# A change to a kernel

A Trainium2 kernel in raw Bass. Each change is traced through the code before it is run; then its result is given, and at the end why.

## The inputs

From the reference program:

~~~python
kernel_name = 'mk_dlrm_tower_d1_rec_r8_18ee69'
~~~

The reference program's inputs, by name, type and shape:

~~~text
dense_ctx: float32 [1024, 16]
ids: int32 [1024, 39]
tbl_0: float32 [12500, 16]
tbl_1: float32 [1250, 16]
tbl_2: float32 [12500, 16]
tbl_3: float32 [12500, 16]
tbl_4: float32 [12500, 16]
tbl_5: float32 [125000, 16]
tbl_6: float32 [1250, 16]
tbl_7: float32 [1250, 16]
tbl_8: float32 [1000, 16]
tbl_9: float32 [1000, 16]
tbl_10: float32 [12500, 16]
tbl_11: float32 [1250, 16]
tbl_12: float32 [1250, 16]
tbl_13: float32 [12500, 16]
tbl_14: float32 [12500, 16]
tbl_15: float32 [12500, 16]
tbl_16: float32 [12500, 16]
tbl_17: float32 [125000, 16]
tbl_18: float32 [125000, 16]
tbl_19: float32 [1000, 16]
tbl_20: float32 [1000, 16]
tbl_21: float32 [1250, 16]
tbl_22: float32 [1000, 16]
tbl_23: float32 [1000, 16]
tbl_24: float32 [12500, 16]
tbl_25: float32 [12500, 16]
tbl_26: float32 [125000, 16]
tbl_27: float32 [1250, 16]
tbl_28: float32 [12500, 16]
tbl_29: float32 [1250, 16]
tbl_30: float32 [1250, 16]
tbl_31: float32 [1250, 16]
tbl_32: float32 [125000, 16]
tbl_33: float32 [125000, 16]
tbl_34: float32 [12500, 16]
tbl_35: float32 [12500, 16]
tbl_36: float32 [125000, 16]
tbl_37: float32 [125000, 16]
tbl_38: float32 [12500, 16]
W_top1: float32 [400, 512]
b_top1: float32 [512]
W_top2: float32 [512, 256]
b_top2: float32 [256]
W_top3: float32 [256, 1]
L0_rec_f0: float32 [1521, 128]
L0_rec_f1: float32 [4992, 128]
L0_rec_f2: float32 [4992, 128]
~~~

## The kernel

This version passes the check below.

~~~python
import concourse.bass as bass
from concourse import mybir
from contextlib import ExitStack
F32 = mybir.dt.float32
F32R = mybir.dt.float32r
I32 = mybir.dt.int32
ALU = mybir.AluOpType
ACT = mybir.ActivationFunctionType
AX = mybir.AxisListType
BATCH = 1024
FIELDS = 39
DIM = 16
CROSS = 128
DENSE = 16
HID1 = 512
HID2 = 256
DENSE3 = 64 + DENSE
TILE_B = 128
TILES = BATCH // TILE_B
TILE_COLS = TILE_B * DIM
GROUP_COLS = 512
GROUPS = TILE_COLS // GROUP_COLS
ROWS = 128
SLOTS = TILE_COLS // ROWS
SLOTS_G = SLOTS // GROUPS
SLOT_B = ROWS // DIM
SHIFTS = (FIELDS + 1) // 2
PER_TILE = 3
PAIR_TILES = -(-SHIFTS // PER_TILE)
PAIR_ROWS = PER_TILE * FIELDS
TURNED_ROWS = PAIR_ROWS + PAIR_TILES - 1
SHIFT_DMAS = PER_TILE + PAIR_TILES - 1
UNITS = -(-FIELDS // 4)
RING = 5
VECTOR_UNITS = (2, 5, 8)
SCALAR_UNITS = tuple(u for u in range(UNITS) if u not in VECTOR_UNITS)
ORDER = (*range(1, PAIR_TILES), 0)
DIRECT = 4
SPLIT = PAIR_TILES - DIRECT
PRODUCTS_AT = {
    1: {(0, 0): (0, 1), (0, 2): (2,), (0, 3): (3,), (0, 4): (4, 5), (1, 0): (6,)},
    2: {(4, 2): (0,), (4, 4): (1,), (5, 0): (2,), (5, 2): (3,), (5, 3): (4,), (5, 4): (5,), (6, 0): (6,)},
    3: {(8, 2): (0,), (8, 4): (1, 2), (9, 0): (3,), (9, 2): (4,), (9, 3): (5,), (9, 4): (6,)},
    0: {(13, 2): (0, 1), (13, 3): (2,), (13, 4): (3, 4), (14, 0): (5,), (14, 2): (6,)}}
HIGH_AT = {
    1: {(1, 0): (4,), (1, 1): (5,), (1, 4): (6,)},
    2: {(6, 0): (4,), (6, 3): (5,), (6, 6): (6,)},
    3: {(10, 0): (4,), (10, 3): (5,), (10, 6): (6,)},
    0: {(14, 1): (4,), (14, 3): (5,), (14, 6): (6,)}}
LOW_AT = {
    1: {(1, 0): (4,), (1, 1): (5,), (1, 3): (6,)},
    2: {(6, 1): (4,), (6, 2): (5,), (6, 4): (6,)},
    3: {(10, 1): (4,), (10, 2): (5,), (10, 4): (6,)},
    0: {(14, 2): (4,), (14, 3): (5,), (14, 4): (6,)}}
FIRST_LAYER_AT = {
    1: {(0, 5): (0,), (0, 7): (1,), (0, 9): (2,), (1, 1): (3,), (1, 6): (4,), (1, 8): (5,), (2, 0): (6,)},
    2: {(4, 9): (0,), (5, 2): (1,), (5, 6): (2,), (6, 0): (3,), (6, 7): (4,), (7, 0): (5,), (7, 3): (6,)},
    3: {(8, 9): (0,), (9, 2): (1,), (9, 6): (2,), (10, 0): (3,), (10, 8): (4,), (11, 0): (5,), (11, 3): (6,)},
    0: {(13, 8): (0,), (14, 1): (1,), (14, 3): (2,), (14, 5): (3,), (14, 8): (4,), (15, 1): (5,), (15, 3): (6,)}}
HIGH_X1_AT = {1: (2, 3), 2: (7, 4), 3: (11, 4), 0: (15, 4)}
LOW_X1_AT = {1: (2, 2), 2: (7, 2), 3: (11, 2), 0: (15, 2)}
SUM_X1_AT = {1: (2, 4), 2: (7, 4), 3: (11, 4), 0: (15, 4)}
TURN_X0R_AT = {1: (0, 5), 2: (4, 6), 3: (8, 5), 0: (12, 7)}
COPY_X0R_AT = {1: (0, 6), 2: (4, 7), 3: (8, 6), 0: (12, 7)}
TURN_EMB_AT = ((10, 6), (11, 1), (11, 5), (11, 9))
COPY_X0T_AT = ((10, 7), (11, 1), (11, 6), (11, 9))
GRAM_AT = {i: ((i + 2) % SLOTS, 3) for i in range(SLOTS)} | {1: (4, 4), 2: (4, 8)}
COPY_GRAM_AT = {i: ((i + 2) % SLOTS, 6) for i in range(SLOTS)} | {0: (4, 1), 1: (4, 6), 2: (4, 9)}
THIRD_LAYER_FROM = (1, 8)
COPY_S3_AT = (3, 4)
X2_RING = 4
PLACE = {0: 0, 1: 4, 6: 8, 2: 12, 5: 16, 8: 20, 9: 24, 3: 27, 4: 31, 7: 35}
KEPT = 27
HEAD = 12
FOLDS = ((4, 27, 0, 8), (7, 35, 8, 4))
def unit_fields(u):
    return 4 * u, min(4 * u + 4, FIELDS)
def pair_rows(k):
    return len(range(k, SHIFTS, PAIR_TILES)) * FIELDS
def cin_tower(nc, ids, tables, ident, block_mask, w0a, w0b, w1, w2, dense_t, wt1, wt1d, bt1, wt2, bt2, wt3, out):
    with ExitStack() as ctx:
        def sb(name, shape, dt=F32):
            return ctx.enter_context(nc.sbuf_tensor(name, shape, dt))
        def bank(name):
            return ctx.enter_context(nc.psum_tensor(name, [128, 512], F32))
        def sem(name):
            return ctx.enter_context(nc.semaphore(name))
        eye = sb("eye", [128, 128])
        mask = sb("mask", [128, SLOT_B])
        W0h = sb("W0h", [PAIR_ROWS, SPLIT, CROSS], F32R)
        W0l = sb("W0l", [PAIR_ROWS, SPLIT, CROSS], F32R)
        W0 = sb("W0", [PAIR_ROWS, DIRECT, CROSS])
        W1h = sb("W1h", [128, FIELDS * CROSS], F32R)
        W1l = sb("W1l", [128, FIELDS * CROSS], F32R)
        W2 = sb("W2", [128, FIELDS, CROSS])
        BT1 = sb("BT1", [128, HID1 // 128])
        BT2 = sb("BT2", [128, HID2 // 128])
        WT3 = sb("WT3", [128, HID2 // 128])
        idx = sb("idx", [128, FIELDS], I32)
        emb = sb("emb", [128, TURNED_ROWS * DIM])
        x0T = sb("x0T", [128, TILE_COLS])
        pairs_h = sb("pairs_h", [128, SPLIT, GROUP_COLS], F32R)
        pairs_l = sb("pairs_l", [128, SPLIT, GROUP_COLS], F32R)
        x0r = sb("x0r", [128, 2, SLOTS_G, FIELDS + 1])
        x1h = sb("x1h", [128, 2, GROUP_COLS], F32R)
        x1l = sb("x1l", [128, 2, GROUP_COLS], F32R)
        scaled = sb("scaled", [128, 2, FIELDS, CROSS])
        x2 = sb("x2", [128, X2_RING, CROSS])
        spread = sb("spread", [128, X2_RING, FIELDS + 1, SLOT_B])
        gram = sb("gram", [128, FIELDS + 1, TILE_B])
        S = sb("S", [128, 3, BATCH])
        with nc.sbuf_tensor("shifted", [128, 2, PAIR_TILES, GROUP_COLS], F32) as shifted:
            pass
        WT1h = sb("WT1h", [128, 3, HID1], F32R)
        WT1l = sb("WT1l", [128, 3, HID1], F32R)
        WT2h = sb("WT2h", [128, 2, 2 * HID2], F32R)
        WT2l = sb("WT2l", [128, 2, 2 * HID2], F32R)
        dense3 = sb("dense3", [DENSE3, 2, BATCH // 2], F32R)
        WT1d3 = sb("WT1d3", [DENSE3, HID1], F32R)
        dense3_raw = x0T[0:DENSE3, 0:BATCH].rearrange("p (h c) -> p h c", h=2)
        WT1d3_raw = sb("WT1d3_raw", [DENSE3, HID1])
        WT1_raw = emb[:, 0:3 * HID1].rearrange("p (c n) -> p c n", c=3)
        WT2_raw = x0T[:, BATCH:2 * BATCH].rearrange("p (c n) -> p c n", c=2)
        Sh = (pairs_h[:], W1h[:, 0:3 * 512].rearrange("p (c n) -> p c n", c=3))
        Sl = (pairs_l[:], W1l[:, 0:3 * 512].rearrange("p (c n) -> p c n", c=3))
        hid1 = scaled[:, 0, 0:16, :].rearrange("p (k c) m -> p k (c m)", k=HID1 // 128)
        hid2 = scaled[:, 0, 16:24, :].rearrange("p (k c) m -> p k (c m)", k=HID2 // 128)
        hid1h = W1h[:, 3 * 512:3 * 512 + 2048].rearrange("p (k n) -> p k n", k=HID1 // 128)
        hid1l = W1l[:, 3 * 512:3 * 512 + 2048].rearrange("p (k n) -> p k n", k=HID1 // 128)
        y = x2[:, 0, 0:TILES]
        SPLITS = ([(Sh[0][:, c, :], Sl[0][:, c, :], S[:, c, 0:512]) for c in range(3)]
                  + [(WT1h[:, c, :], WT1l[:, c, :], WT1_raw[:, c, :]) for c in range(3)]
                  + [(WT1d3[:], WT1d3[64:64 + DENSE, :], WT1d3_raw[:])]
                  + [(dense3[:, h, :], dense3[32:32 + DENSE, h, :], dense3_raw[:, h, :]) for h in range(2)]
                  + [(WT2h[:, c, :], WT2l[:, c, :], WT2_raw[:, c, :]) for c in range(2)])
        LOWS = [(low, whole, high) for high, low, whole in SPLITS]
        LOWS[6] = (WT1d3[64:64 + DENSE, :], WT1d3_raw[64:64 + DENSE, :], WT1d3[64:64 + DENSE, :])
        for h in range(2):
            rows = slice(32, 32 + DENSE)
            LOWS[7 + h] = (dense3[rows, h, :], dense3_raw[rows, h, :], dense3[rows, h, :])
        SPLIT_HIGH_AT = [(i, u) for i in range(12, 16) for u in (1, 4, 7)][:len(SPLITS)]
        SPLIT_LOW_AT = [(i, step) for i in range(12, 16) for step in (2, 3, 4)][:len(SPLITS)]
        w0_a = shifted[0:PAIR_ROWS, 0, :, 0:CROSS]
        w0_b = shifted[0:PAIR_ROWS, 1, :, 0:CROSS]
        ring = [bank(f"ring{i}") for i in range(RING)]
        x1_ps = bank("x1_ps")
        misc_ps = bank("misc_ps")
        gram_ps = bank("gram_ps")
        weights_in = sem("weights_in")
        tower_in = sem("tower_in")
        w1_in = sem("w1_in")
        w1_high = sem("w1_high")
        w1_low = sem("w1_low")
        w0_summed = sem("w0_summed")
        w0_high = sem("w0_high")
        w0_low = sem("w0_low")
        ones_set = sem("ones_set")
        idx_in = sem("idx_in")
        gathered = sem("gathered")
        emb_copied = sem("emb_copied")
        emb_turned = sem("emb_turned")
        x0T_copied = sem("x0T_copied")
        shifted_in = [sem("shifted_in0"), sem("shifted_in1")]
        x0r_turned = sem("x0r_turned")
        x0r_copied = sem("x0r_copied")
        products_made = sem("products_made")
        highs_made = sem("highs_made")
        lows_made = sem("lows_made")
        pairs_used = sem("pairs_used")
        x1_high = sem("x1_high")
        x1_low = sem("x1_low")
        unit_made = sem("unit_made")
        scalar_scaled = sem("scalar_scaled")
        vector_scaled = sem("vector_scaled")
        x2_summed = sem("x2_summed")
        folded = sem("folded")
        spread_made = sem("spread_made")
        gram_made = sem("gram_made")
        gram_copied = sem("gram_copied")
        s3_made = sem("s3_made")
        s3_copied = sem("s3_copied")
        hid1_made = sem("hid1_made")
        hid1_copied = sem("hid1_copied")
        hid1_high = sem("hid1_high")
        hid1_low = sem("hid1_low")
        tower_high = sem("tower_high")
        tower_low = sem("tower_low")
        sums_high = sem("sums_high")
        sums_low = sem("sums_low")
        hid2_made = sem("hid2_made")
        hid2_copied = sem("hid2_copied")
        y_made = sem("y_made")
        y_copied = sem("y_copied")
        y_out = sem("y_out")
        NS = len(SCALAR_UNITS)
        NV = len(VECTOR_UNITS)
        def scaled_before(u, slot):
            if u in VECTOR_UNITS:
                return vector_scaled, slot * NV + VECTOR_UNITS.index(u) + 1
            return scalar_scaled, slot * NS + SCALAR_UNITS.index(u) + 1
        E = FIELDS * DIM
        copies = ((emb[:, E:2 * E], emb[:, 0:E]), (emb[:, 2 * E:3 * E], emb[:, 0:E]),
                  (emb[:, 3 * E:TURNED_ROWS * DIM], emb[:, 0:TURNED_ROWS * DIM - 3 * E]))
        def copy_x0T_round(r, bank):
            return (x0T[0:TURNED_ROWS, :].rearrange("f (b d) -> f d b", d=DIM)[:, 4 * r:4 * r + 4, :],
                    bank[0:TURNED_ROWS, :].rearrange("f (d b) -> f d b", d=4))
        def tiles(eng, body):
            body(0, True, 2)
            with eng.Fori(1, TILES - 2) as t:
                body(t, False, 2)
            body(TILES - 2, False, 1)
            body(TILES - 1, False, 0)
        block = ctx.enter_context(nc.Block())
        @block.sync
        def _(sp):
            sp.dma_start(eye[:], ident).then_inc(weights_in, 16)
            sp.dma_start(mask[:], block_mask).then_inc(weights_in, 16)
            sp.dma_start(w0_a, w0a).then_inc(weights_in, 16)
            sp.dma_start(w0_b, w0b).then_inc(weights_in, 16)
            sp.dma_start(W2[:], w1).then_inc(w1_in, 16)
            def shift_group(t, g):
                n = t * GROUPS + g
                p = g % 2
                if g == 0:
                    if isinstance(t, int) and t == 0:
                        sp.wait_ge(w0_low, 2)
                    sp.wait_ge(x0T_copied, (t + 1) * 4)
                elif not (isinstance(n, int) and n < 2):
                    sp.wait_ge(pairs_used, (n - 1) * PAIR_TILES)
                cols = slice(g * GROUP_COLS, (g + 1) * GROUP_COLS)
                for i in range(PER_TILE):
                    start = -PAIR_TILES * i % FIELDS
                    sp.dma_start(shifted[i * FIELDS:(i + 1) * FIELDS, p, 0, :], x0T[start:start + FIELDS, cols]
                                 ).then_inc(shifted_in[p], 16)
                for k in range(1, PAIR_TILES):
                    sp.dma_start(shifted[0:pair_rows(k), p, k, :], x0T[k:k + pair_rows(k), cols]
                                 ).then_inc(shifted_in[p], 16)
            def body(t, first, left):
                for g in range(GROUPS):
                    shift_group(t, g)
                    if first and g == 0:
                        sp.wait_ge(w1_low, 1)
                        sp.dma_start(W2[:], w2).then_inc(w1_in, 16)
            tiles(sp, body)
            sp.wait_ge(pairs_used, TILES * GROUPS * PAIR_TILES)
            for dst, src in ((WT1_raw, wt1), (WT1d3_raw[:], wt1d), (dense3_raw, dense_t), (WT2_raw, wt2),
                             (BT1[:], bt1), (BT2[:], bt2), (WT3[:], wt3)):
                sp.dma_start(dst, src).then_inc(tower_in, 16)
            sp.wait_ge(y_copied, 1)
            sp.dma_start(out, y).then_inc(y_out, 16)
            sp.wait_ge(y_out, 16)
        @block.gpsimd
        def _(pool):
            def load_idx(t):
                if not isinstance(t, int) or t > 0:
                    pool.wait_ge(gathered, t * FIELDS * 16)
                pool.dma_start(idx[:], ids[:, bass.ds(t, 1), :].rearrange("p t f -> p (t f)")
                               if not isinstance(t, int) else ids[:, t, :]).then_inc(idx_in, 16)
            def idx_loaded(t):
                pool.wait_ge(idx_in, (t + 1) * 16)
            def rows_gathered(t):
                pool.wait_ge(gathered, (t + 1) * FIELDS * 16)
            def gather(t, fields):
                for f in fields:
                    pool.indirect_dma_start(
                        emb[:, f * DIM:(f + 1) * DIM], None, tables[f],
                        bass.IndirectOffsetOnAxis(ap=idx[:, f:f + 1], axis=0)).then_inc(gathered, 16)
            def repeat(c):
                pool.tensor_copy(*copies[c]).then_inc(emb_copied, 1)
            def make_spread(t, i):
                slot = t * SLOTS + i
                g, j = divmod(i, SLOTS_G)
                if j == 0:
                    pool.wait_ge(x0r_copied, t * GROUPS + g + 1)
                if not isinstance(slot, int) or slot >= X2_RING:
                    pool.wait_ge(gram_made, slot - X2_RING + 1)
                pool.tensor_tensor(
                    spread[:, i % X2_RING, :, :],
                    x0r[:, g % 2, j, :].unsqueeze(2).to_broadcast([128, FIELDS + 1, SLOT_B]),
                    mask[:].unsqueeze(1).to_broadcast([128, FIELDS + 1, SLOT_B]),
                    ALU.mult).then_inc(spread_made, 1)
            def fold(t, i, n):
                unit, source, onto, k = FOLDS[n]
                slot = t * SLOTS + i
                pool.wait_ge(scalar_scaled, slot * NS + SCALAR_UNITS.index(unit) + 1)
                pool.tensor_tensor(scaled[:, i % 2, onto:onto + k, :], scaled[:, i % 2, onto:onto + k, :],
                                   scaled[:, i % 2, source:source + k, :], ALU.add).then_inc(folded, 1)
            load_idx(0)
            idx_loaded(0)
            gather(0, range(FIELDS))
            pool.wait_ge(emb_turned, 4)
            load_idx(1)
            idx_loaded(1)
            gather(1, range(HEAD))
            pool.wait_ge(weights_in, 64)
            pool.wait_ge(ones_set, 1)
            def body(t, first, left):
                for i in range(SLOTS):
                    if i == 9 and left:
                        rows_gathered(t + 1)
                    if i == 13 and left > 1:
                        idx_loaded(t + 2)
                    make_spread(t, i)
                    if i < 9 and left:
                        gather(t + 1, range(HEAD + 3 * i, HEAD + 3 * i + 3))
                    fold(t, i, 0)
                    if i == 9 and left:
                        repeat(0)
                    fold(t, i, 1)
                    if i == 9 and left:
                        repeat(1)
                        repeat(2)
                    if i == 12 and left > 1:
                        pool.wait_ge(emb_turned, (t + 2) * 4)
                        load_idx(t + 2)
                    if i >= 13 and left > 1:
                        gather(t + 2, range(4 * i - 52, 4 * i - 48))
            tiles(pool, body)
        @block.scalar
        def _(act):
            act.wait_ge(w0_summed, 1)
            nc.scalar.activation(W0h[:], w0_a[:, DIRECT:PAIR_TILES, :], ACT.Copy).then_inc(w0_high, 1)
            act.wait_ge(w1_in, 16)
            nc.scalar.activation(W1h[:], W2[:].rearrange("p f m -> p (f m)"), ACT.Copy).then_inc(w1_high, 1)
            def copy_x0T(t, rounds=range(4)):
                for r in rounds:
                    act.wait_ge(emb_turned, t * 4 + r + 1)
                    if r == 0:
                        act.wait_ge(products_made, t * GROUPS * PAIR_TILES)
                        act.wait_ge(shifted_in[1], t * (GROUPS // 2) * SHIFT_DMAS * 16)
                        act.wait_ge(x0r_turned, t * GROUPS)
                    nc.scalar.activation(*copy_x0T_round(r, misc_ps), ACT.Copy).then_inc(x0T_copied, 1)
            def copy_x0r(t, g):
                n = t * GROUPS + g
                act.wait_ge(x0r_turned, n + 1)
                if isinstance(n, int) and n < 2:
                    act.wait_ge(ones_set, 1)
                else:
                    act.wait_ge(vector_scaled, (n - 1) * SLOTS_G * NV)
                    act.wait_ge(spread_made, (n - 1) * SLOTS_G)
                nc.scalar.activation(x0r[:, g % 2, :, 0:FIELDS],
                                     misc_ps[:, 0:SLOTS_G * FIELDS].rearrange("p (j f) -> p j f", f=FIELDS),
                                     ACT.Copy).then_inc(x0r_copied, 1)
            def high_pairs(t, g, numbers):
                n = t * GROUPS + g
                for o in numbers:
                    rows = pair_rows(ORDER[o])
                    act.wait_ge(products_made, n * PAIR_TILES + o + 1)
                    if o == DIRECT and not (isinstance(n, int) and n == 0):
                        act.wait_ge(pairs_used, n * PAIR_TILES)
                    nc.scalar.activation(pairs_h[0:rows, o - DIRECT, :], shifted[0:rows, g % 2, ORDER[o], :],
                                         ACT.Copy).then_inc(highs_made, 1)
            def high_x1(t, g):
                n = t * GROUPS + g
                act.wait_ge(pairs_used, (n + 1) * PAIR_TILES)
                if not (isinstance(n, int) and n < 2):
                    act.wait_ge(unit_made, (n - 1) * SLOTS_G * UNITS)
                nc.scalar.activation(x1h[:, g % 2, :], x1_ps[:], ACT.Copy).then_inc(x1_high, 1)
            def scale_unit(t, i, u):
                slot = t * SLOTS + i
                g, j = divmod(i, SLOTS_G)
                a, b = unit_fields(u)
                act.wait_ge(unit_made, slot * UNITS + u + 1)
                for f in range(a, b):
                    last = nc.scalar.activation(scaled[:, i % 2, PLACE[u] + f - a, :],
                                                ring[u % RING][:, (f - a) * CROSS:(f - a + 1) * CROSS],
                                                ACT.Copy, scale=x0r[:, g % 2, j, f:f + 1])
                last.then_inc(scalar_scaled, 1)
            def copy_gram(t, i):
                slot = t * SLOTS + i
                act.wait_ge(gram_made, slot + 1)
                if i == 0 and not (isinstance(t, int) and t == 0):
                    act.wait_ge(s3_copied, 2 * t)
                nc.scalar.activation(gram[:, :, i * SLOT_B:(i + 1) * SLOT_B],
                                     gram_ps[:, 0:(FIELDS + 1) * SLOT_B].rearrange("p (f b) -> p f b", b=SLOT_B),
                                     ACT.Copy).then_inc(gram_copied, 1)
            act.wait_ge(gathered, FIELDS * 16)
            for c in (1, 2):
                nc.scalar.activation(*copies[c], ACT.Copy).then_inc(emb_copied, 1)
            for r in (0, 2):
                act.wait_ge(emb_turned, r + 1)
                nc.scalar.activation(*copy_x0T_round(r, ring[r]), ACT.Copy).then_inc(x0T_copied, 1)
            copy_x0r(0, 0)
            high_pairs(0, 0, range(DIRECT, PAIR_TILES))
            high_x1(0, 0)
            def body(t, first, left):
                for i in range(SLOTS):
                    g, j = divmod(i, SLOTS_G)
                    if j == 0:
                        act.wait_ge(x0r_copied, t * GROUPS + g + 1)
                    if not (first and i < 2):
                        act.wait_ge(x2_summed, (t * SLOTS + i - 1) * 2)
                    for u in SCALAR_UNITS:
                        scale_unit(t, i, u)
                        for slot, place in COPY_GRAM_AT.items():
                            if place == (i, u) and slot + 2 < SLOTS:
                                copy_gram(t, slot)
                            elif place == (i, u) and not first:
                                copy_gram(t - 1, slot)
                        for r, place in enumerate(COPY_X0T_AT):
                            if place == (i, u) and left:
                                copy_x0T(t + 1, [r])
                        for gn in range(GROUPS):
                            if gn == 0 and not left:
                                continue
                            tn = t if gn else t + 1
                            if COPY_X0R_AT[gn] == (i, u):
                                copy_x0r(tn, gn)
                            high_pairs(tn, gn, HIGH_AT[gn].get((i, u), ()))
                            if HIGH_X1_AT[gn] == (i, u):
                                high_x1(tn, gn)
                        if not left and (i, u) in SPLIT_HIGH_AT:
                            n = SPLIT_HIGH_AT.index((i, u))
                            if n == 0:
                                act.wait_ge(pairs_used, TILES * GROUPS * PAIR_TILES)
                                act.wait_ge(x1_low, 2 * TILES * GROUPS)
                                act.wait_ge(s3_copied, TILES)
                            elif n == 3:
                                act.wait_ge(tower_in, 7 * 16)
                            high, _, whole = SPLITS[n]
                            nc.scalar.activation(high, whole, ACT.Copy).then_inc(tower_high, 1)
            tiles(act, body)
            for i in range(SLOTS - 2, SLOTS):
                copy_gram(TILES - 1, i)
            def hidden1(h):
                for k in range(HID1 // 128):
                    act.wait_ge(hid1_made, 4 * h + k + 1)
                    if h > 0:
                        act.wait_ge(hid1_low, k + 1)
                    nc.scalar.activation(hid1[:, k, :], ring[k][:], ACT.Relu, bias=BT1[:, k:k + 1]
                                         ).then_inc(hid1_copied, 1)
            def hidden2(h):
                for k in range(HID2 // 128):
                    act.wait_ge(hid2_made, 2 * h + k + 1)
                    if h > 0:
                        act.wait_ge(y_made, 1)
                    nc.scalar.activation(hid2[:, k, :], (x1_ps, ring[4])[k][:], ACT.Relu, bias=BT2[:, k:k + 1]
                                         ).then_inc(hid2_copied, 1)
            def high_sums(c, a, b):
                nc.scalar.activation(Sh[1][:, c, a - 512:b - 512], S[:, c, a:b], ACT.Copy).then_inc(sums_high, 1)
            act.wait_ge(x2_summed, 2 * (TILES * SLOTS - 1))
            hidden1(0)
            act.wait_ge(unit_made, TILES * SLOTS * UNITS)
            high_sums(slice(0, 1), 512, BATCH)
            high_sums(slice(1, 3), 512, BATCH - TILE_B)
            hidden2(0)
            act.wait_ge(s3_copied, 2 * TILES)
            high_sums(slice(1, 3), BATCH - TILE_B, BATCH)
            hidden1(1)
            hidden2(1)
            act.wait_ge(y_made, 2)
            nc.scalar.activation(y, gram_ps[:, 0:TILES], ACT.Copy).then_inc(y_copied, 1)
        @block.vector
        def _(dve):
            nc.vector.memset(x0r[:, :, :, FIELDS:FIELDS + 1], 1.0).then_inc(ones_set, 1)
            dve.wait_ge(weights_in, 64)
            whole = slice(0, DIRECT)
            nc.vector.tensor_tensor(W0[:], w0_a[:, whole, :], w0_b[:, whole, :], ALU.add).then_inc(w0_low, 1)
            parts = slice(DIRECT, PAIR_TILES)
            nc.vector.tensor_tensor(w0_a[:, parts, :], w0_a[:, parts, :], w0_b[:, parts, :], ALU.add
                                    ).then_inc(w0_summed, 1)
            dve.wait_ge(w0_high, 1)
            nc.vector.tensor_tensor(W0l[:], w0_a[:, DIRECT:PAIR_TILES, :], W0h[:].bitcast(F32), ALU.subtract).then_inc(w0_low, 1)
            dve.wait_ge(w1_high, 1)
            nc.vector.tensor_tensor(W1l[:], W2[:].rearrange("p f m -> p (f m)"), W1h[:].bitcast(F32),
                                    ALU.subtract).then_inc(w1_low, 1)
            def make_products(t, g, numbers):
                n = t * GROUPS + g
                for o in numbers:
                    k = ORDER[o]
                    rows = pair_rows(k)
                    if o == 0:
                        dve.wait_ge(x0T_copied, (t + 1) * 4)
                        dve.wait_ge(shifted_in[g % 2], (t * (GROUPS // 2) + g // 2 + 1) * SHIFT_DMAS * 16)
                    if k == 0:
                        dve.wait_ge(products_made, n * PAIR_TILES + o)
                    second = shifted[0:rows, g % 2, k, :] if k else x0T[0:rows, g * GROUP_COLS:(g + 1) * GROUP_COLS]
                    nc.vector.tensor_tensor(shifted[0:rows, g % 2, k, :], shifted[0:rows, g % 2, 0, :], second,
                                            ALU.mult).then_inc(products_made, 1)
            def low_pairs(t, g, numbers):
                n = t * GROUPS + g
                for o in numbers:
                    rows = pair_rows(ORDER[o])
                    if o == DIRECT and not (isinstance(n, int) and n == 0):
                        dve.wait_ge(pairs_used, n * PAIR_TILES)
                    dve.wait_ge(highs_made, n * SPLIT + o - DIRECT + 1)
                    nc.vector.tensor_tensor(pairs_l[0:rows, o - DIRECT, :], shifted[0:rows, g % 2, ORDER[o], :],
                                            pairs_h[0:rows, o - DIRECT, :].bitcast(F32), ALU.subtract
                                            ).then_inc(lows_made, 1)
            def low_x1(t, g):
                n = t * GROUPS + g
                dve.wait_ge(pairs_used, (n + 1) * PAIR_TILES)
                dve.wait_ge(x1_high, n + 1)
                nc.vector.tensor_tensor(x1l[:, g % 2, :], x1_ps[:], x1h[:, g % 2, :].bitcast(F32),
                                        ALU.subtract).then_inc(x1_low, 1)
            def sum_x1(t, g):
                n = t * GROUPS + g
                nb = GROUP_COLS // DIM
                nc.vector.tensor_reduce(S[:, 0, bass.ds(n * nb, nb)],
                                        x1_ps[:].rearrange("p (b d) -> p b d", d=DIM), AX.X, ALU.add
                                        ).then_inc(x1_low, 1)
            def scale_unit(t, i, u):
                slot = t * SLOTS + i
                g, j = divmod(i, SLOTS_G)
                a, b = unit_fields(u)
                if u == VECTOR_UNITS[0] and not (isinstance(slot, int) and slot < 2):
                    dve.wait_ge(x2_summed, 2 * (slot - 1))
                dve.wait_ge(unit_made, slot * UNITS + u + 1)
                nc.vector.tensor_tensor(scaled[:, i % 2, PLACE[u]:PLACE[u] + b - a, :],
                                        ring[u % RING][:, 0:(b - a) * CROSS].rearrange("p (f m) -> p f m", m=CROSS),
                                        x0r[:, g % 2, j, a:b].unsqueeze(2).to_broadcast([128, b - a, CROSS]),
                                        ALU.mult).then_inc(vector_scaled, 1)
            def sum_x2(t, i, half):
                slot = t * SLOTS + i
                if half == 0:
                    dve.wait_ge(scalar_scaled, (slot + 1) * NS)
                    dve.wait_ge(vector_scaled, (slot + 1) * NV)
                    dve.wait_ge(folded, (slot + 1) * len(FOLDS))
                    if not isinstance(slot, int) or slot >= X2_RING:
                        dve.wait_ge(gram_made, slot - X2_RING + 1)
                cols = slice(64 * half, 64 * half + 64)
                nc.vector.tensor_reduce(x2[:, i % X2_RING, cols],
                                        scaled[:, i % 2, 0:KEPT, cols].rearrange("p f m -> p m f"), AX.X, ALU.add
                                        ).then_inc(x2_summed, 1)
            def copy_s3(t):
                dve.wait_ge(s3_made, t + 1)
                cols = bass.ds(t * TILE_B, TILE_B)
                nc.vector.tensor_copy(S[:, 2, cols], misc_ps[:, 0:TILE_B]).then_inc(s3_copied, 1)
                nc.vector.tensor_copy(S[:, 1, cols], gram[:, FIELDS, :]).then_inc(s3_copied, 1)
            dve.wait_ge(gathered, FIELDS * 16)
            nc.vector.tensor_copy(*copies[0]).then_inc(emb_copied, 1)
            for r in (1, 3):
                dve.wait_ge(emb_turned, r + 1)
                nc.vector.tensor_copy(*copy_x0T_round(r, ring[r])).then_inc(x0T_copied, 1)
            make_products(0, 0, range(PAIR_TILES))
            low_pairs(0, 0, range(DIRECT, PAIR_TILES))
            low_x1(0, 0)
            sum_x1(0, 0)
            def body(t, first, left):
                for i in range(SLOTS):
                    g, j = divmod(i, SLOTS_G)
                    if j == 0:
                        dve.wait_ge(x0r_copied, t * GROUPS + g + 1)
                    before = not (first and i == 0)
                    tb, ib = (t, i - 1) if i else (t - 1, SLOTS - 1)
                    for step in range(5):
                        if step in (0, 2, 4):
                            scale_unit(t, i, VECTOR_UNITS[step // 2])
                        elif before:
                            sum_x2(tb, ib, step // 2)
                        if (i, step) == COPY_S3_AT and not first:
                            copy_s3(t - 1)
                        for gn in range(GROUPS):
                            if gn == 0 and not left:
                                continue
                            tn = t if gn else t + 1
                            make_products(tn, gn, PRODUCTS_AT[gn].get((i, step), ()))
                            low_pairs(tn, gn, LOW_AT[gn].get((i, step), ()))
                            if LOW_X1_AT[gn] == (i, step):
                                low_x1(tn, gn)
                            if SUM_X1_AT[gn] == (i, step):
                                sum_x1(tn, gn)
                        if not left and (i, step) in SPLIT_LOW_AT:
                            n = SPLIT_LOW_AT.index((i, step))
                            dve.wait_ge(tower_high, n + 1)
                            low, whole, high = LOWS[n]
                            nc.vector.tensor_tensor(low, whole, high.bitcast(F32), ALU.subtract
                                                    ).then_inc(tower_low, 1)
            tiles(dve, body)
            sum_x2(TILES - 1, SLOTS - 1, 0)
            sum_x2(TILES - 1, SLOTS - 1, 1)
            def split_hidden1(h):
                for k in range(HID1 // 128):
                    dve.wait_ge(hid1_copied, 4 * h + k + 1)
                    if h > 0:
                        dve.wait_ge(hid2_made, 2)
                    nc.vector.tensor_copy(hid1h[:, k, :], hid1[:, k, :]).then_inc(hid1_high, 1)
                    dve.wait_ge(hid1_high, 4 * h + k + 1)
                    nc.vector.tensor_tensor(hid1l[:, k, :], hid1[:, k, :], hid1h[:, k, :].bitcast(F32),
                                            ALU.subtract).then_inc(hid1_low, 1)
            def low_sums(n, c, a, b):
                dve.wait_ge(sums_high, n)
                nc.vector.tensor_tensor(Sl[1][:, c, a - 512:b - 512], S[:, c, a:b],
                                        Sh[1][:, c, a - 512:b - 512].bitcast(F32), ALU.subtract
                                        ).then_inc(sums_low, 1)
            dve.wait_ge(unit_made, TILES * SLOTS * UNITS)
            split_hidden1(0)
            low_sums(1, slice(0, 1), 512, BATCH)
            low_sums(2, slice(1, 3), 512, BATCH - TILE_B)
            copy_s3(TILES - 1)
            low_sums(3, slice(1, 3), BATCH - TILE_B, BATCH)
            split_hidden1(1)
        @block.tensor
        def _(pe):
            def turn_emb(t, rounds=range(4)):
                by_dim = emb[:].rearrange("p (f d) -> p d f", d=DIM)
                for r in rounds:
                    if r == 0:
                        pe.wait_ge(emb_copied, (t + 1) * len(copies))
                    if isinstance(t, int) and t == 0:
                        bank = ring[r]
                    else:
                        bank = misc_ps
                        if r == 0:
                            pe.wait_ge(x0r_copied, t * GROUPS)
                        else:
                            pe.wait_ge(x0T_copied, t * 4 + r)
                    for q in range(4):
                        mm = nc.tensor.transpose(bank[0:TURNED_ROWS, q * TILE_B:(q + 1) * TILE_B],
                                                 by_dim[:, 4 * r + q, :], eye[:])
                    mm.then_inc(emb_turned, 1)
            def before_x0r(t, g):
                n = t * GROUPS + g
                if g == 0:
                    pe.wait_ge(x0T_copied, (t + 1) * 4)
                else:
                    pe.wait_ge(x0r_copied, n)
                    if g == 2 and not (isinstance(t, int) and t == 0):
                        pe.wait_ge(s3_copied, 2 * t)
            def turn_x0r(g):
                for j in range(SLOTS_G):
                    c = g * GROUP_COLS + j * ROWS
                    mm = nc.tensor.transpose(misc_ps[:, j * FIELDS:(j + 1) * FIELDS],
                                             x0T[0:FIELDS, c:c + ROWS], eye[0:FIELDS, 0:FIELDS])
                mm.then_inc(x0r_turned, 1)
            def first_layer(t, g, o):
                n = t * GROUPS + g
                if o == 0 and not (isinstance(n, int) and n == 0):
                    pe.wait_ge(x1_low, 2 * n)
                k = ORDER[o]
                rows = slice(0, pair_rows(k))
                if o < DIRECT:
                    pe.wait_ge(products_made, n * PAIR_TILES + o + 1)
                    mm = nc.tensor.matmul(x1_ps[:], W0[rows, o, :], shifted[rows, g % 2, k, :],
                                          start=(o == 0), stop=False)
                else:
                    pe.wait_ge(lows_made, n * SPLIT + o - DIRECT + 1)
                    high, low = pairs_h[rows, o - DIRECT, :], pairs_l[rows, o - DIRECT, :]
                    nc.tensor.matmul(x1_ps[:], W0h[rows, o - DIRECT, :], high, start=False, stop=False)
                    nc.tensor.matmul(x1_ps[:], W0l[rows, o - DIRECT, :], high, start=False, stop=False)
                    mm = nc.tensor.matmul(x1_ps[:], W0h[rows, o - DIRECT, :], low,
                                          start=False, stop=(o == PAIR_TILES - 1))
                mm.then_inc(pairs_used, 1)
            def unit(t, i, u):
                slot = t * SLOTS + i
                g, j = divmod(i, SLOTS_G)
                a, b = unit_fields(u)
                if u >= RING:
                    pe.wait_ge(*scaled_before(u - RING, slot))
                elif not (isinstance(slot, int) and slot == 0):
                    pe.wait_ge(*scaled_before(u + UNITS - RING, slot - 1))
                w = slice(a * CROSS, b * CROSS)
                c = slice(j * ROWS, (j + 1) * ROWS)
                dst = ring[u % RING][:, 0:(b - a) * CROSS]
                if j == 0 and u == 0:
                    pe.wait_ge(x1_high, t * GROUPS + g + 1)
                nc.tensor.matmul(dst, x1h[:, g % 2, c], W1h[:, w], start=True, stop=False)
                nc.tensor.matmul(dst, x1h[:, g % 2, c], W1l[:, w], start=False, stop=False)
                if j == 0 and u == 0:
                    pe.wait_ge(x1_low, 2 * (t * GROUPS + g) + 1)
                nc.tensor.matmul(dst, x1l[:, g % 2, c], W1h[:, w], start=False, stop=True).then_inc(unit_made, 1)
            def gram_slot(t, i):
                slot = t * SLOTS + i
                pe.wait_ge(x2_summed, 2 * (slot + 1))
                pe.wait_ge(spread_made, slot + 1)
                if not isinstance(slot, int) or slot > 0:
                    pe.wait_ge(gram_copied, slot)
                nc.tensor.matmul(gram_ps[:, 0:(FIELDS + 1) * SLOT_B], x2[:, i % X2_RING, :],
                                 spread[:, i % X2_RING, :, :].rearrange("p f b -> p (f b)"),
                                 start=True, stop=True).then_inc(gram_made, 1)
            def third_layer(t, fields):
                if fields[0] == 0:
                    pe.wait_ge(gram_copied, (t + 1) * SLOTS)
                    pe.wait_ge(w1_in, 32)
                    if isinstance(t, int) and t == TILES - 1:
                        pe.wait_ge(x0r_copied, TILES * GROUPS)
                        pe.wait_ge(s3_copied, 2 * t)
                    else:
                        pe.wait_ge(x0r_copied, (t + 1) * GROUPS + 2)
                for f in fields:
                    mm = nc.tensor.matmul(misc_ps[:, 0:TILE_B], W2[:, f, :], gram[:, f, :],
                                          start=(f == 0), stop=(f == FIELDS - 1))
                if fields[-1] == FIELDS - 1:
                    mm.then_inc(s3_made, 1)
            pe.wait_ge(weights_in, 64)
            turn_emb(0)
            before_x0r(0, 0)
            turn_x0r(0)
            pe.wait_ge(w0_low, 2)
            for o in range(PAIR_TILES):
                first_layer(0, 0, o)
            def body(t, first, left):
                for i in range(SLOTS):
                    if first and i == 0:
                        pe.wait_ge(w1_low, 1)
                    for u in range(UNITS):
                        for gn in range(GROUPS):
                            if TURN_X0R_AT[gn] == (i, u) and (gn or left):
                                before_x0r(t if gn else t + 1, gn)
                        unit(t, i, u)
                        for slot, place in GRAM_AT.items():
                            if place == (i, u) and slot + 2 < SLOTS:
                                gram_slot(t, slot)
                            elif place == (i, u) and not first:
                                gram_slot(t - 1, slot)
                        for r, place in enumerate(TURN_EMB_AT):
                            if place == (i, u) and left:
                                turn_emb(t + 1, [r])
                        for gn in range(GROUPS):
                            if gn == 0 and not left:
                                continue
                            if TURN_X0R_AT[gn] == (i, u):
                                turn_x0r(gn)
                            for o in FIRST_LAYER_AT[gn].get((i, u), ()):
                                first_layer(t if gn else t + 1, gn, o)
                        f = 2 * (i * UNITS + u - THIRD_LAYER_FROM[0] * UNITS - THIRD_LAYER_FROM[1])
                        if not first and 0 <= f < FIELDS:
                            third_layer(t - 1, range(f, min(f + 2, FIELDS)))
            tiles(pe, body)
            gram_slot(TILES - 1, SLOTS - 2)
            def three_passes(dst, wh, wl, xh, xl, start, stop):
                nc.tensor.matmul(dst, wh, xh, start=start, stop=False)
                nc.tensor.matmul(dst, wl, xh, start=False, stop=False)
                return nc.tensor.matmul(dst, wh, xl, start=False, stop=stop)
            def hidden1(h, k):
                rows = slice(128 * k, 128 * k + 128)
                if h > 0:
                    pe.wait_ge(hid1_copied, k + 1)
                nc.tensor.matmul(ring[k][:], WT1d3[:, rows], dense3[:, h, :], start=True, stop=False)
                for c in range(3):
                    mm = three_passes(ring[k][:], WT1h[:, c, rows], WT1l[:, c, rows], Sh[h][:, c, :], Sl[h][:, c, :],
                                      False, c == 2)
                mm.then_inc(hid1_made, 1)
            def hidden2(h):
                for k in range(HID2 // 128):
                    if h > 0:
                        pe.wait_ge(hid2_copied, k + 1)
                    for c in range(HID1 // 128):
                        pe.wait_ge(hid1_low, 4 * h + c + 1)
                        cols = slice(256 * (c % 2) + 128 * k, 256 * (c % 2) + 128 * k + 128)
                        mm = three_passes((x1_ps, ring[4])[k][:], WT2h[:, c // 2, cols], WT2l[:, c // 2, cols],
                                          hid1h[:, c, :], hid1l[:, c, :], c == 0, c == HID1 // 128 - 1)
                    mm.then_inc(hid2_made, 1)
            def result(h):
                pe.wait_ge(hid2_copied, 2 * h + 2)
                for b in range(4):
                    for c in range(HID2 // 128):
                        mm = nc.tensor.matmul(gram_ps[:, 4 * h + b:4 * h + b + 1], hid2[:, c, 128 * b:128 * b + 128],
                                              WT3[:, c:c + 1], start=(c == 0), stop=(c == HID2 // 128 - 1))
                mm.then_inc(y_made, 1)
            pe.wait_ge(tower_low, len(SPLITS))
            pe.wait_ge(scalar_scaled, TILES * SLOTS * NS)
            pe.wait_ge(vector_scaled, TILES * SLOTS * NV)
            for k in range(3):
                hidden1(0, k)
            gram_slot(TILES - 1, SLOTS - 1)
            hidden1(0, 3)
            third_layer(TILES - 1, range(FIELDS))
            hidden2(0)
            result(0)
            pe.wait_ge(sums_low, 3)
            for k in range(4):
                hidden1(1, k)
            hidden2(1)
            result(1)
def kernel(**inputs):
    import numpy as np
    import concourse.bacc as bacc
    from concourse.bass_utils import run_bass_kernel_spmd
    a = {k: np.asarray(v) for k, v in inputs.items()}
    f0 = a["L0_rec_f0"].reshape(FIELDS, FIELDS, CROSS)
    g = np.arange(FIELDS)
    w0 = np.zeros((2, PER_TILE, FIELDS, PAIR_TILES, CROSS), f0.dtype)
    for i in range(PER_TILE):
        for k in range(PAIR_TILES):
            if k + PAIR_TILES * i < SHIFTS:
                one, other = (g - PAIR_TILES * i) % FIELDS, (g + k) % FIELDS
                w0[0, i, :, k] = f0[one, other]
                if k + i > 0:
                    w0[1, i, :, k] = f0[other, one]
    w0 = w0.reshape(2, PAIR_ROWS, PAIR_TILES, CROSS)[:, :, list(ORDER), :]
    def thrice(x):
        t = np.zeros((DENSE3, x.shape[1]), x.dtype)
        t[0:DENSE] = t[32:32 + DENSE] = t[64:64 + DENSE] = x
        return t
    def by_partition(x, width):
        return x.reshape(-1, 128, width).transpose(1, 0, 2)
    arrays = {
        "ids": a["ids"].reshape(TILES, TILE_B, FIELDS).transpose(1, 0, 2),
        "ident": np.eye(128, dtype=np.float32),
        "block_mask": np.kron(np.eye(SLOT_B, dtype=np.float32), np.ones((DIM, 1), np.float32)),
        "w0a": w0[0], "w0b": w0[1],
        "w1": a["L0_rec_f1"].reshape(FIELDS, CROSS, CROSS).transpose(1, 0, 2),
        "w2": a["L0_rec_f2"].reshape(FIELDS, CROSS, CROSS).transpose(1, 0, 2),
        "dense_t": thrice(a["dense_ctx"].T).reshape(DENSE3, 2, BATCH // 2),
        "wt1": by_partition(a["W_top1"][:3 * CROSS], HID1),
        "wt1d": thrice(a["W_top1"][3 * CROSS:]),
        "bt1": a["b_top1"].reshape(-1, 128).T,
        "wt2": by_partition(a["W_top2"], HID2).reshape(128, 2, 2 * HID2),
        "bt2": a["b_top2"].reshape(-1, 128).T,
        "wt3": a["W_top3"].reshape(-1, 128).T,
    }
    arrays |= {f"tbl_{f}": a[f"tbl_{f}"] for f in range(FIELDS)}
    arrays = {f"in_{k}": np.ascontiguousarray(v) for k, v in arrays.items()}
    nc = bacc.Bacc("TRN2", target_bir_lowering=False, num_devices=1)
    aps = {k[3:]: nc.dram_tensor(k, v.shape, mybir.dt.from_np(v.dtype), kind="ExternalInput").ap()
           for k, v in arrays.items()}
    tables = [aps.pop(f"tbl_{f}") for f in range(FIELDS)]
    out = nc.dram_tensor("out_y", (128, TILES), F32, kind="ExternalOutput").ap()
    cin_tower(nc, tables=tables, out=out, **aps)
    r = run_bass_kernel_spmd(nc, [arrays], core_ids=[0])
    return np.ascontiguousarray(r.results[0]["out_y"].T).reshape(BATCH, 1)
~~~

## The check

Each version is built for the chip and then run in the instruction-level simulator with its race detector on. The run must end, and the outputs must be finite and agree with the reference within bounds. A version can fail by a data race, a semaphore race, a deadlock, NaN or inf, wrong values, a read of memory that it has not written, or a refusal by the build. The simulator fills memory that was never written with NaN and refuses most reads of bytes that still belong to an earlier tile.

## Change 1, to the kernel above

~~~diff
--- before.py
+++ after.py
@@ -138,7 +138,8 @@
         for h in range(2):
             rows = slice(32, 32 + DENSE)
             LOWS[7 + h] = (dense3[rows, h, :], dense3_raw[rows, h, :], dense3[rows, h, :])
-        SPLIT_HIGH_AT = [(i, u) for i in range(12, 16) for u in (1, 4, 7)][:len(SPLITS)]
+        SPLIT_HIGH_AT = {(12, 0): (0,), (12, 1): (1, 2), (13, 0): (3,), (13, 1): (4, 5), (14, 0): (6,), (14, 1): (7, 8),
+                         (15, 0): (9,), (15, 1): (10,)}
         SPLIT_LOW_AT = [(i, step) for i in range(12, 16) for step in (2, 3, 4)][:len(SPLITS)]
         w0_a = shifted[0:PAIR_ROWS, 0, :, 0:CROSS]
         w0_b = shifted[0:PAIR_ROWS, 1, :, 0:CROSS]
@@ -279,6 +280,16 @@
                     x0r[:, g % 2, j, :].unsqueeze(2).to_broadcast([128, FIELDS + 1, SLOT_B]),
                     mask[:].unsqueeze(1).to_broadcast([128, FIELDS + 1, SLOT_B]),
                     ALU.mult).then_inc(spread_made, 1)
+            def split_high(i, place):
+                for n in SPLIT_HIGH_AT.get((i, place), ()):
+                    if n == 0:
+                        pool.wait_ge(pairs_used, TILES * GROUPS * PAIR_TILES)
+                        pool.wait_ge(x1_low, 2 * TILES * GROUPS)
+                        pool.wait_ge(s3_copied, TILES)
+                    elif n == 3:
+                        pool.wait_ge(tower_in, 7 * 16)
+                    high, _, whole = SPLITS[n]
+                    pool.tensor_copy(high, whole).then_inc(tower_high, 1)
             def fold(t, i, n):
                 unit, source, onto, k = FOLDS[n]
                 slot = t * SLOTS + i
@@ -306,7 +317,11 @@
                     fold(t, i, 0)
                     if i == 9 and left:
                         repeat(0)
+                    if not left:
+                        split_high(i, 0)
                     fold(t, i, 1)
+                    if not left:
+                        split_high(i, 1)
                     if i == 9 and left:
                         repeat(1)
                         repeat(2)
@@ -409,16 +424,6 @@
                             high_pairs(tn, gn, HIGH_AT[gn].get((i, u), ()))
                             if HIGH_X1_AT[gn] == (i, u):
                                 high_x1(tn, gn)
-                        if not left and (i, u) in SPLIT_HIGH_AT:
-                            n = SPLIT_HIGH_AT.index((i, u))
-                            if n == 0:
-                                act.wait_ge(pairs_used, TILES * GROUPS * PAIR_TILES)
-                                act.wait_ge(x1_low, 2 * TILES * GROUPS)
-                                act.wait_ge(s3_copied, TILES)
-                            elif n == 3:
-                                act.wait_ge(tower_in, 7 * 16)
-                            high, _, whole = SPLITS[n]
-                            nc.scalar.activation(high, whole, ACT.Copy).then_inc(tower_high, 1)
             tiles(act, body)
             for i in range(SLOTS - 2, SLOTS):
                 copy_gram(TILES - 1, i)
@@ -682,10 +687,16 @@
                                           start=(f == 0), stop=(f == FIELDS - 1))
                 if fields[-1] == FIELDS - 1:
                     mm.then_inc(s3_made, 1)
+            def keep_warm(n):
+                for _ in range(n):
+                    nc.tensor.transpose(ring[4][:, 0:128], eye[:], eye[:])
             pe.wait_ge(weights_in, 64)
+            pe.wait_ge(gathered, (FIELDS - 5) * 16)
+            keep_warm(32)
             turn_emb(0)
             before_x0r(0, 0)
             turn_x0r(0)
+            keep_warm(64)
             pe.wait_ge(w0_low, 2)
             for o in range(PAIR_TILES):
                 first_layer(0, 0, o)
~~~

### Trace

1. The diff, in order.
 - `SPLIT_HIGH_AT` changes from a list of (i, u) to a dict keyed (i, place) holding n = 0..10.
 - `split_high` is new on gpsimd: it waits on `pairs_used`, `x1_low`, `s3_copied` and `tower_in`, copies `whole` to `high`, and increments `tower_high`.
 - The pool body calls it after each of the two folds when `left` is 0.
 - The ACT block with the same waits and copies is removed.
 - PE gains `keep_warm(n)`, which transposes `eye` into `ring[4][:, 0:128]`. It also gains `pe.wait_ge(gathered, 34*16)`, 32 transposes before `turn_emb(0)` and 64 after `turn_x0r(0)`.

2. Coverage of the dict. (12,0):0, (12,1):1,2, (13,0):3, (13,1):4,5, (14,0):6, (14,1):7,8, (15,0):9, (15,1):10. That is 11 copies in ascending order, and `len(SPLITS)` is 3+3+1+2+2 = 11. The queue runs them in order, so `tower_high >= n+1` on DVE still means copy n. `left` is 0 only in `body(TILES - 1, False, 0)`, so they run once.

3. Operands. Each `whole` is in SBUF: `S`, `emb`, `x0T`, `WT1d3_raw`. Each `high` is in SBUF too: `pairs_h`, `WT1h`, `WT1d3`, `dense3`, `WT2h`. No PSUM operand reaches gpsimd. Shapes are [128,512] or [80,512] on both sides. The F32 to F32R copy mirrors `nc.vector.tensor_copy(hid1h...)`. The Trainium skill does not say how gpsimd rounds float32r, but the low part is computed from the stored high, so an error there is at most the dropped rounding remainder. Nothing printed shows a refusal.

4. Can the pool overwrite bytes still in use? `pairs_h` is read by DVE `low_pairs` and by PE. The wait for `pairs_used` at 8*4*7 = 224 follows PE's last matmul, which itself waited on `lows_made`, which waited on `highs_made`. `WT1h`, `WT2h`, `dense3` and `WT1d3` reuse the bytes of `shifted`. Its DMAs, products and ACT reads all precede the same PE matmuls. `pool.wait_ge(pairs_used, ...)` at n=0 covers these, and later copies follow it on the queue.

5. Are the sources ready? `S[:, 0, 0:512]` comes from `sum_x1`; 2*32 = 64 increments of `x1_low` are awaited. `S[:, 1:3, 0:512]` holds tiles 0 to 3, two increments each, so `s3_copied >= 8` is exact. The raw weights need `tower_in >= 112`, which is all seven DMAs; the pool waits for that at n=3, before any raw source.

6. Removed ACT waits. Which later ACT reads leaned on them? `BT1` in `hidden1(0)`: ACT waits `hid1_made`, PE had waited `tower_low` 11, DVE `tower_high`, pool `tower_in`. That chain holds. `high_sums` over `S[:, 0, 512:]` follows `hid1_made` on the same chain, and the pool had waited `x1_low` 64. `high_sums(slice(1, 3), 512, 896)` needs `s3_copied` 14; `copy_gram(7, 0)` on ACT waits `2 * t` = 14. `W1h` is overwritten only after `unit_made` reaches its total.

7. Does DVE waiting on the pool close a cycle? At (12,2) DVE has scaled u=5 and waits for `tower_high` 1. The pool needs `fold(12,0)`, so ACT unit 4 of slot 12. PE units 0 to 4 need ring releases from slot 11 units 5 to 9; DVE's u=8 was at (11,4). PE's `gram_slot` at (12,3) is slot 10, whose sums ended at (11,3). No block. At (12,3) the pool needs `fold(12,1)`, ACT unit 7; PE unit 7 needs u=2, scaled at step 0. At (12,4), u=8 is scaled before the wait for `tower_high` 3, and copies 1 and 2 come together at (12,1).

8. A later trip: at (13,2) n=3 waits `tower_in`; SP issues those DMAs after `pairs_used` 224 alone. `fold(13,0)` needs ACT slot 13, which waits for `x2_summed` through slot 11 within the tile, whose second half is issued at (12,3) before the low split there. Last trip: at (15,3) DVE waits for 11, and the pool issues copy 10 after `fold(15,1)`. `make_spread(15)` needs the gram of slot 11, made at (13,3). No deadlock.

9. `keep_warm` memory. `eye` is loaded: `pe.wait_ge(weights_in, 64)` covers all four DMAs. `ring[4]` is not among `ring[r]`, r = 0..3, used by `turn_emb(0)` and the copies. Its next writer is PE's own unit 4 with `start=True`, and its first reader waits `unit_made`. Matmuls on PE complete in program order, so the 96 unsignalled writes land first. Output is 128 columns of fp32, inside one bank.

10. Does the new `gathered` wait have a unique meaning? `gather(0, range(FIELDS))` issues 39 indirect DMAs, each `.then_inc(gathered, 16)`, with no wait between them. PE now waits for 34*16 = 544 while the total is 624. As the Trainium skill's DMA page states, completion is not ordered between DMAs even on one queue, and each +16 is built from 16 independent engine increments. So 544 can be reached with fields 0..33 landed, or with fractions from fields 34..38 filling in. Different increments can meet this wait.

11. Could some line order those increments? Every other wait on `gathered` names a full outstanding set: 39*16, then (t+1)*39*16, and the second batch starts only after `emb_turned` 4. `weights_in` 64, `shifted_in` and `tower_in` 112 are likewise totals. No line stands between gather 33 and gather 34, so nothing closes this one.

12. Data effect. Nothing reads `emb` on the strength of 544: `turn_emb(0)` still waits `emb_copied` 3, and its producers wait 624. So values stay right, and the trouble is only the ambiguous wait itself.

13. Weighing. The moved splits, the aliases and the waits all close. The remaining fault is the partial wait at 544 on a semaphore fed by 39 concurrent DMAs, met at the very start. A semaphore race is forecast there. The doubt is whether the detector treats one gpsimd queue's increments as ordered; if so, the version should pass.

Verdict before the run: it fails with a semaphore race (chance of passing: 40 in 100).

### Result

The version failed with a semaphore race.

~~~text
SemaphoreRace: PE (I-6131) waits for semaphore $110 gathered >= 544, which can be met by Pool (I-259) (incremented it to 16), Pool (I-262) (incremented it to 32), Pool (I-265) (incremented it to 48), Pool (I-268) (incremented it to 64), Pool (I-271) (incremented it to 80), Pool (I-274) (incremented it to 96), Pool (I-277) (incremented it to 112), Pool (I-280) (incremented it to 128), Pool (I-283) (incremented it to 144), Pool (I-286) (incremented it to 160), Pool (I-289) (incremented it to 176), Pool (I-292) (incremented it to 192), Pool (I-295) (incremented it to 208), Pool (I-298) (incremented it to 224), Pool (I-301) (incremented it to 240), Pool (I-304) (incremented it to 256), Pool (I-307) (incremented it to 272), Pool (I-310) (incremented it to 288), Pool (I-313) (incremented it to 304), Pool (I-316) (incremented it to 320), Pool (I-319) (incremented it to 336), Pool (I-322) (incre
~~~

## Trying a fix

Step 10 found this fault: the message's PE wait `gathered >= 544` is `(FIELDS - 5) * 16`, while Pool's first batch reaches 624. The printed list is cut. The repair waits for all 39 gathers, which adds no wait between Pool's DMAs.

~~~diff
--- before.py
+++ after.py
@@ -692,5 +692,5 @@
                     nc.tensor.transpose(ring[4][:, 0:128], eye[:], eye[:])
             pe.wait_ge(weights_in, 64)
-            pe.wait_ge(gathered, (FIELDS - 5) * 16)
+            pe.wait_ge(gathered, FIELDS * 16)
             keep_warm(32)
             turn_emb(0)
~~~

All 39 first-batch increments are needed for 624. The next `gathered` increments follow Pool's wait for `emb_turned` 4, hence PE's new wait, so none can fill it early. No cycle arises, since those gathers need nothing from PE. Both `keep_warm` calls and the moved splits remain. The residual risk is a hidden fault in the Pool copies to F32R or in their later waits. Chance of passing: 86 in 100.

The patched version passed the check.

The run confirms that a wait for the first batch's full total removes the race and that the moved splits and both `keep_warm` calls pass with it; the patched version was not run on a chip. The patch cures the fault. It gives up starting the first warm-up while part of the first batch is in flight. A Pool wait for 544 between fields 33 and 34 would keep PE's wait, but hold the last five gathers back.

## Why change 1 failed

A wait below the total of the DMAs in flight can be met by different sets of their increments. The skill's DMA page supports this: each SWDGE DMA adds sixteen independent +1s, and an intermediate value does not tell which bytes landed. Before the change, every wait on `gathered` named the full total of a batch, and PE relied on `emb_copied`.

Only the checker objects, by the code: the wait guards `keep_warm(32)`, which reads `eye`. A chip would start the warm-up at a varying time with the same data (not run).

The trace in hindsight. Steps 10, 11 and 12 decided the case and hold. The result settles the doubt in step 13: the detector does not take the increments of one Pool queue's DMAs as ordered. The patched version keeps the moved splits and both `keep_warm` calls, so its pass agrees with what steps 3, 7, 8 and 9 closed.

To carry over. When a wait is added on a semaphore, check that each increment it does not count is ordered after that wait or after the increments that it counts, even if the wait serves only as a timing cue.
